# A change to a kernel

A Trainium2 kernel in raw Bass. Each change is traced through the code before it is run; then its result is given, and at the end why.

## The inputs

From the reference program:

~~~python
kernel_name = 'mk_early_fusion_d2_tok_img768_r4_3024fa'
~~~

The reference program's inputs, by name, type and shape:

~~~text
x: float32 [16, 3, 128, 128]
txt: float32 [16, 32, 192]
L0_tok_ln_weight: float32 [3840]
L0_tok_ln_bias: float32 [3840]
L0_tok_proj_weight: float32 [192, 3840]
L0_tok_proj_bias: float32 [192]
L0_attn_W_reduce: float32 [192, 96]
L0_attn_b_reduce: float32 [96]
L0_attn_W_qkv: float32 [96, 288]
L0_attn_b_qkv: float32 [288]
L0_attn_W_proj: float32 [96, 192]
L0_attn_b_proj: float32 [192]
L0_ffn_w_router: float32 [192, 8]
L0_ffn_wi: float32 [8, 192, 768]
L0_ffn_wo: float32 [8, 768, 192]
L1_attn_w_qkv: float32 [576, 192]
L1_attn_w_proj: float32 [192, 192]
L1_attn_b_proj: float32 [192]
L1_ffn_slot_params: float32 [192, 8, 4]
L1_ffn_scale: float32 []
L1_ffn_W_down: float32 [8, 192, 24]
L1_ffn_b_down: float32 [8, 24]
L1_ffn_W_up: float32 [8, 24, 192]
L1_ffn_b_up: float32 [8, 192]
~~~

## The kernel

This version passes the check below. Parts that the changes do not touch are left out, as marked.

~~~python
from contextlib import ExitStack
import concourse.bass as bass
from concourse import mybir
ALU = mybir.AluOpType
ACT = mybir.ActivationFunctionType
F32 = mybir.dt.float32
AX_X = mybir.AxisListType.X
AX_XY = mybir.AxisListType.XY
B, C, IMG, PATCH = 16, 3, 128, 16
SIDE = IMG // PATCH
IMG_TOK = SIDE * SIDE
TXT_TOK = 32
N = IMG_TOK + TXT_TOK
D = 192
HD = D // 2
PAIRS = B // 2
PATCH_DIM = PATCH * PATCH * 5 * C
K_IN = C * PATCH * PATCH
K_HALO = C * 4 * PATCH
KT_IN = K_IN // 128
KT = KT_IN + 2
HALO2 = K_HALO - 128
W_TILES = 5 * KT_IN + 1
J, NB, QB = 4, 3, 32
TOK = NB * 128
TILES = J * NB
# ... lines 27 to 31 left out
E, F = 8, 768
S = 2 * N
CAP = int(2 * 1.25 * S / E)
PADCAP = 64
FT = F // 128
SLOTS = PAIRS * CAP
DT = D - 128
WI_COLS = F + FT // 2 * 128
NW = 3
# ... lines 41 to 46 left out
CONSTS = [("ident", 128), ("ones", 128), ("tri", 96), ("l1mask", 96), ("iota", CAP), ("vmask", 32),
          ("upmask", 2 * NS), ("rev", E), ("mult", KT), ("headmask", GRP)]
# ... lines 49 to 52 left out
CONST_W = _at
W_CHUNKS = (0, 5, 15, 25, W_TILES)
ATTN0_DMAS = 9
LAYER1_DMAS = 9
# ... lines 57 to 62 stand in the diff
    with ExitStack() as ctx:
        def sb(name, shape, dt=F32):
            return ctx.enter_context(nc.sbuf_tensor("sb_" + name, shape, dt))
        sems = {}
        def sem(name):
            if name not in sems:
                sems[name] = ctx.enter_context(nc.semaphore(name))
            return sems[name]
        def need(eng, name, count):
            if count > 0:
                eng.wait_ge(sem(name), count)
        PS = ctx.enter_context(nc.psum_tensor("banks", [128, 8, 512], F32))
        cst = sb("cst", [128, CONST_W])
        def const(name, rows=128):
            a, w = CONST_AT[name]
            return cst[0:rows, a:a + w]
        ident = const("ident")
# ... lines 80 to 85 stand in the diff
        w_space = sb("w_tok_e_out", [128, PAIRS * E // 2, D])
        w_tok = w_space[:, 0:W_TILES]
        w_tok2 = sb("w_tok2", [HALO2, D])
        ln_w = sb("ln_w", [128, W_TILES + 1])
        ln_b = sb("ln_b", [128, W_TILES + 1])
        x_space = sb("tok_xeT", [128, 2 * E * PAIRS * CAP + 16])
        nx = KT * 128
# ... lines 93 to 99 stand in the diff
        tok_stat = sb("tok_stat", [128, 2, 8])
        tok_mid = sb("tok_mid", [128, 2, D])
        w_red = sb("w_red", [HD, 2, C1])
        b_red = sb("b_red", [C1, 1])
# ... lines 104 to 125 left out
        xn2 = sb("xn2", [128, J, NB, D])
# ... lines 127 to 129 left out
        r_sum = sb("r_first_sum", [128, J, E])
# ... lines 131 to 135 left out
        onehot = turn_space[:, 0:2 * NB * E * CAP].rearrange("t (q b s) -> t q b s", q=2, b=NB)
# ... lines 137 to 139 left out
        xeT = x_space[:, 0:2 * ne].rearrange("k (a e g c) -> k a e g c", a=2, e=E, g=PAIRS)
        wi_sl = sb("wi_sl", [128, NW, WI_COLS])
# ... lines 142 to 179 left out
        def flip(dst, src):
            rows = src.shape[0]
# ... lines 182 to 188 left out
        def _(sp):
            def load_images(n):
                q = n % 4
                if n >= 4:
                    sp.wait_ge(sem("tok_ps"), n - 3)
                sp.dma_start(x_k[:, q, 0:KT - 1], xin[n]).then_inc(sem(f"x_in{q}"), 16)
                sp.dma_start(x_k[0:HALO2, q, KT - 1], xhalo[n]).then_inc(sem(f"x_in{q}"), 16)
            def load_expert(e):
# ... lines 197 to 199 left out
                sp.dma_start(wi_sl[0:HD, q, 0:F], wi[e, :, 0]).then_inc(sem(f"wexp_in{q}"), 16)
                sp.dma_start(wi_sl[HD:128, q, 0:F], wi[e, 0:128 - HD, 1]).then_inc(sem(f"wexp_in{q}"), 16)
# ... lines 202 to 215 left out
            sp.dma_start(h[:, :, 2], txt.rearrange("(j b) t d -> (b t) j d", j=J)).then_inc(sem("txt_in"), 16)
# ... lines 217 to 220 left out
            for dst, src in [(w_red[:], wred), (b_red[:], bred), (w_qkv0[0:C1], wqkv0),
# ... lines 222 to 224 left out
                sp.dma_start(dst, src).then_inc(sem("attn0_in"), 16)
# ... lines 226 to 230 left out
            for dst, src in [(w_q1[:], wq1), (w_kv1[:], wkv1), (w_proj1[0:HD], wproj1),
# ... lines 232 to 234 left out
                sp.dma_start(dst, src).then_inc(sem("layer1_in"), 16)
# ... lines 236 to 239 left out
            for j in range(J):
# ... lines 241 to 246 left out
        def _(gp):
            def add_power(dst, var, rows, width, eps, n):
                own = p_var[0:rows, at[0]:at[0] + width]
                at[0] += width
                gp.tensor_scalar(own, var, eps, None, ALU.add).then_inc(sem("p_var"), 1)
                gp.wait_ge(sem("p_var"), n)
                return gp.tensor_tensor(dst, own, half[0:rows, 0:width], ALU.pow)
            at = [0]
            sets = [0]
            def then(ins):
                sets[0] += 1
# ... lines 258 to 263 stand in the diff
            then(gp.memset(masks[:], 0.0))
            then(gp.memset(prob[:], 0.0))
            then(gp.memset(xrT[C1:C1 + 1], 1.0))
            then(gp.memset(oT[C1:C1 + 1], 1.0))
            then(gp.memset(comb[:], 0.0))
            then(gp.memset(w_space[:, W_TILES:], 0.0))
            for b in range(4):
                then(gp.memset(qmask[QB * b:QB * b + QB, b:b + 1], 1.0))
            for a in (0, 64):
                then(gp.memset(masks[a:a + QB, 1, a:a + 64], 1.0))
                then(gp.memset(masks[a + QB:a + 64, 1, a + QB:a + 64], 1.0))
# ... lines 275 to 280 stand in the diff
            calls = [0]
            def token_scale(n):
                calls[0] += 1
                gp.wait_ge(sem("tok_var"), n + 1)
                add_power(tok_stat[:, n % 2, 4:5], tok_stat[:, n % 2, 3:4], 128, 1, LN_EPS, calls[0]
                          ).then_inc(sem("tok_rs"), 1)
            def norm_scale(name, j, dst, mv):
                calls[0] += 1
                gp.wait_ge(sem(name + "_mv"), NB * j + NB)
                add_power(dst[:], mv[:, :, 1], 128, NB, LN_EPS, calls[0]).then_inc(sem(name + "_rs"), 1)
            gp.wait_ge(sem("w_eff"), KT)
            gp.tensor_copy(w_eff[:, :, D], const("mult")).then_inc(sem("mult_ready"), 1)
# ... lines 293 to 304 left out
            for j in range(J):
                norm_scale("r", j, rs_r, mv_r)
            calls[0] += 1
            gp.wait_ge(sem("slot_ss"), 1)
            add_power(slot_s[:, 4], slot_s[:, 0], HD, 2 * PS_, 0.0, calls[0]).then_inc(sem("slot_rs"), 1)
            gp.wait_ge(sem("eo_ps"), 2 * E)
            gp.memset(o1T[HD:HD + 1, 0], 1.0).then_inc(sem("pads_zero"), 1)
            gp.wait_ge(sem("pads_zero"), 2)
            def soft_scale(j):
                gp.wait_ge(sem("s_var"), 2 * j + 2)
                gp.tensor_tensor(soft_st[:, 2:4].rearrange("t a b -> t (a b)"), soft_st[:, 0:2].rearrange("t a b -> t (a b)"),
                                 half[:, 0:2 * NB], ALU.pow).then_inc(sem("s_rs"), 1)
            for j in range(J):
                norm_scale("b", j, rs_b, mv_b)
            for j in range(J):
                soft_scale(j)
        @block.tensor
        def _(pe):
            def weight_sums():
# ... lines 324 to 330 left out
                nc.tensor.matmul(PS[:, 0, 0:D], ln_b[0:HALO2, W_TILES:W_TILES + 1].to_broadcast([HALO2, 128]), w_tok2[:],
                                 start=False, stop=True).then_inc(sem("bias_row_ps"), 1)
                pe.wait_ge(sem("cst_in"), 16)
                for t in range(KT):
                    pe.wait_ge(sem("w_eff"), t + 1)
                    rows = 128 if t < KT - 1 else HALO2
                    mm = nc.tensor.matmul(PS[:, 1, 0:D], ones[0:rows], w_eff[0:rows, t, 0:D], start=(t == 0), stop=(t == KT - 1))
                mm.then_inc(sem("col_sum_ps"), 1)
                pe.wait_ge(sem("mult_ready"), 1)
            def patches(n, rows_read=0, values_read=0):
                q, bank = n % 4, TOK_BANK[n]
# ... lines 342 to 344 left out
                need(pe, "a_vexp", values_read)
                for t in range(KT):
                    rows = 128 if t < KT - 1 else HALO2
                    nc.tensor.matmul(PS[:, bank, 0:D + 1], x_k[0:rows, q, t], w_eff[0:rows, t],
# ... lines 349 to 360 stand in the diff
                if j == 0:
                    pe.wait_ge(sem("bias_row"), 2)
                for blk in range(NB):
                    pe.wait_ge(sem("a_xn"), NB * j + blk + 1)
# ... lines 365 to 397 left out
            def scores(j):
# ... lines 399 to 404 left out
                for b in range(4):
                    for s in range(SEGS):
                        at = b * N + s * SEG
                        for g in range(NGRP):
                            rows = slice(g * 32, g * 32 + 32)
# ... lines 410 to 439 left out
            def turn_routed(j):
# ... lines 441 to 443 left out
                for blk in range(NB):
                    pe.wait_ge(sem("r_xn"), NB * j + blk + 1)
                    for kh in range(2):
                        mm = flip(PS[0:HD, 2 + kh, blk * 128:(blk + 1) * 128], xn2[:, j, blk, kh * HD:(kh + 1) * HD])
# ... lines 448 to 455 left out
            def count_choices(rd):
# ... lines 457 to 459 left out
                for blk in range(NB):
                    dst = PS[:, 3, TOK + blk * 4 * E:TOK + (blk + 1) * 4 * E].rearrange("t (j e) -> t j e", j=2)
                    for i, src in enumerate(range(NB)):
                        kind = 0 if src == blk else 1 if src < blk else 2
                        nc.tensor.matmul(dst, masks[:, kind], pairs[:, :, src], start=(i == 0), stop=False,
                                         skip_group_check=True)
# ... lines 466 to 490 stand in the diff
                q = e % NW
                pe.wait_ge(sem(f"wexp_in{q}"), 80 * (e // NW) + 80)
                for n in range(FT // 2):
# ... lines 494 to 508 stand in the diff
                    need(pe, "e_out", 4 * (e - 1) + 2 * hf + 2)
                    for pr in range(2):
                        for f in range(FT):
                            if hf == 0 and pr == 0:
                                pe.wait_ge(sem("hidT"), e * FT + f + 1)
                            for z in range(2):
                                g = hf * 4 + pr * 2 + z
                                mm = nc.tensor.matmul(PS[64 * z:64 * z + CAP, 4 + hf, pr * D:(pr + 1) * D],
                                                      hidT[:, e % 2, f, g * CAP:(g + 1) * CAP], wo_sl[:, q, f],
                                                      start=(f == 0), stop=(f == FT - 1), skip_group_check=True)
# ... lines 519 to 525 left out
            def combine(j, part):
                if j == 0:
                    pe.wait_ge(sem("combT"), TILES)
                elif j > 1:
                    pe.wait_ge(sem("moe_h"), 2 * j - 1 + part)
                if (j, part) == (3, 1):
                    pe.wait_ge(sem("b_knorm"), 1)
                for blk in ((0, 1), (2,))[part]:
                    for ep in range(E // 2):
                        if j == 0:
                            pe.wait_ge(sem("e_out"), 8 * ep + 8)
                        for hf in range(2):
                            rows = slice(64 * hf, 64 * hf + 64)
                            mm = nc.tensor.matmul(PS[rows, comb_bank(j, part), blk % 2 * D:(blk % 2 + 1) * D],
                                                  combT[:, NB * j + blk, ep, rows], e_out[:, 2 * j + hf, ep],
                                                  start=(ep == 0), stop=(ep == E // 2 - 1), skip_group_check=True)
# ... lines 542 to 569 left out
            def key_products(j):
# ... lines 571 to 575 left out
                for mh in range(2):
                    for blk in range(NB):
                        for b in range(4):
                            rows = slice(QB * b, QB * b + QB)
# ... lines 580 to 593 left out
            def linear_outputs(j):
# ... lines 595 to 598 left out
                for mh in range(2):
                    for b in range(4):
                        dst = PS[0:HD, 1 + mh, 0:TOK].rearrange("k (x b t) -> k b x t", x=NB, b=4)[:, b]
                        src = q1T[:, mh].rearrange("k (x b t) -> k b x t", x=NB, b=4)[:, b]
                        mm = nc.tensor.matmul(dst, kv_bd[:, b, mh], src, start=True, stop=True)
                mm.then_inc(sem("b_oT_ps"), 1)
            def linear_project(j, part):
# ... lines 606 to 610 left out
                for blk in ((0, 1), (2,))[part]:
                    for mh in range(2):
                        rows = HD + 1 - mh
# ... lines 614 to 617 left out
            def turn_soft(j):
                pe.wait_ge(sem("moe_h"), 2 * J)
# ... lines 620 to 625 left out
            def soft_logits(j):
# ... lines 627 to 632 left out
                for kh in range(2):
                    for b in range(4):
                        src = xsT[:, kh].rearrange("k (x b t) -> k b x t", x=NB, b=4)[:, b]
# ... lines 636 to 646 left out
            def soft_hidden(a, b):
                pe.wait_ge(sem("s_xtT"), b)
                if a == 0:
                    pe.wait_ge(sem("b_q1T"), J)
                    pe.wait_ge(sem("b_o1T"), J)
# ... lines 652 to 658 left out
            def slot_outputs(j):
                pe.wait_ge(sem("s_hidm"), 4 if j == J - 1 else 2)
                if j == 0:
                    pe.wait_ge(sem("b_h"), 2 * J)
                if j == 1:
                    pe.wait_ge(sem("s_xtT"), J)
# ... lines 665 to 669 left out
            def token_outputs(j):
                pe.wait_ge(sem("s_yt"), j + 1)
                pe.wait_ge(sem("s_cmbbd"), j + 1)
                if j == 0:
                    pe.wait_ge(sem("s_lgT"), J)
                    pe.wait_ge(sem("s_dexp"), J)
                need(pe, "y_added", 2 * j - 2)
                banks = ((5, 6), (2, 4))[j % 2]
# ... lines 678 to 766 left out
            weigh_values(3, 1)
            weigh_values(3, 2)
            project(3)
            turn_routed(2)
# ... lines 771 to 787 stand in the diff
                    turn_comb(2 * e - 2)
                    turn_comb(2 * e - 1)
                expert_outer(e)
            pe.wait_ge(sem("layer1_in"), 16 * LAYER1_DMAS)
# ... lines 792 to 860 left out
            token_outputs(3)
        @block.scalar
        def _(act):
            act.preload_act_table_set("natural_log_exp_and_others")
# ... lines 865 to 873 stand in the diff
                nc.scalar.copy(xnT[:], PS[0:HD, 0:2, 0:TOK]).then_inc(sem("a_xnT"), 1)
            def keep_reduced(j):
                act.wait_ge(sem("a_xr_ps"), j + 1)
                need(act, "a_v_ps", 4 * j)
                nc.scalar.activation(xrT[0:C1, 0:TOK], PS[0:C1, 0, 0:TOK], ACT.Identity, bias=b_red[:]
                                     ).then_inc(sem("a_xrT"), 1)
            def keep_queries(j):
                act.wait_ge(sem("a_q_ps"), j + 1)
                need(act, "a_s_ps", j)
                nc.scalar.copy(qT[:, 0:TOK], PS[0:C1, 1, 0:TOK]).then_inc(sem("a_qT"), 1)
            def keep_keys(j):
                act.wait_ge(sem("a_k_ps"), j + 1)
                need(act, "a_s_ps", j)
                hm = const("headmask", C1)
                for r in range(GRP):
                    nc.scalar.activation(k_exp[:, r], PS[0:C1, 0, 0:TOK], ACT.Copy, scale=hm[:, r:r + 1]
                                         ).then_inc(sem("a_kexp"), 1)
            def keep_values(j, b):
# ... lines 892 to 894 left out
                nc.scalar.copy(v_exp[:, j % 2, b].rearrange("k s c -> k (s c)"), PS[:, V_BANK[b % 2], 0:SEGS * C1]
                               ).then_inc(sem("a_vexp"), 1)
            def exp_scores(j):
                act.wait_ge(sem("a_sub"), j + 1)
                pr = prob[:, j % 2].rearrange("t g b r k -> t (g b r) k")[:, :, 0:SEG]
                nc.scalar.activation(pr, pr, ACT.Exp, scale=SCALE0).then_inc(sem("a_exp"), 1)
            def keep_weights(j, g):
# ... lines 902 to 904 left out
                nc.scalar.copy(probT[:, g].rearrange("k b t -> k (b t)"), PS[:, 2 + g % 2, 0:512]).then_inc(sem("a_probT"), 1)
            def keep_outputs(j):
                act.wait_ge(sem("a_oT_ps"), j + 1)
                need(act, "a_proj_ps", j)
                nc.scalar.copy(oT[0:C1].rearrange("c (x b t) -> c x b t", x=NB, b=4),
                               PS[0:C1, 3, 0:TOK].rearrange("c (b x t) -> c x b t", b=4, x=NB)).then_inc(sem("a_oT"), 1)
            def keep_routed(j):
                act.wait_ge(sem("r_xnT_ps"), j + 1)
                need(act, "r_logit_ps", j)
                nc.scalar.copy(xn2T[:], PS[0:HD, 2:4, 0:TOK]).then_inc(sem("r_xnT"), 1)
            def keep_logits(j):
                act.wait_ge(sem("r_logit_ps"), j + 1)
                nc.scalar.copy(logits[:, NB * j:NB * j + NB].rearrange("t b e -> t (b e)"), PS[:, 2, TOK:TOK + NB * E]
                               ).then_inc(sem("r_logit"), 1)
# ... lines 919 to 931 stand in the diff
                    act.wait_ge(sem("hid_ps"), e * FT + f + 1)
                    nc.scalar.activation(hidT[:, e % 2, f], PS[:, HID_BANKS[(e * (FT // 2) + f // 2) % 2][f % 2], 0:SLOTS], ACT.Relu
                                         ).then_inc(sem("hidT"), 1)
            def keep_comb(i):
                act.wait_ge(sem("combT_ps"), i + 1)
                nc.scalar.copy(combT[:, i].rearrange("s e t -> s (e t)"), PS[:, 6 + i % 2, 0:512]).then_inc(sem("combT"), 1)
            def keep_linear_inputs(j):
# ... lines 939 to 941 left out
                nc.scalar.copy(xnT[:], PS[0:HD, 0:2, 0:TOK]).then_inc(sem("b_xnT"), 1)
            def keep_keys_values(j, blk):
# ... lines 944 to 947 left out
                nc.scalar.copy(kv1[:, blk], PS[:, 2 + blk, 0:2 * D]).then_inc(sem("b_kv"), 1)
            def keep_linear_queries(j):
                act.wait_ge(sem("b_q_ps"), j + 1)
                need(act, "b_oT_ps", j)
                nc.scalar.copy(q1T[:], PS[0:HD, 0:2, 0:TOK]).then_inc(sem("b_q1T"), 1)
            def keep_linear_outputs(j):
                act.wait_ge(sem("b_oT_ps"), j + 1)
                need(act, "b_proj_ps", 2 * j)
                nc.scalar.copy(o1T[0:HD], PS[0:HD, 1:3, 0:TOK]).then_inc(sem("b_o1T"), 1)
            def keep_soft_inputs(j):
                act.wait_ge(sem("s_xsT_ps"), j + 1)
                need(act, "s_log_ps", j)
                for kh in range(2):
                    ins = nc.scalar.copy(xsT[:, kh], PS[0:HD, (7, 5)[kh], 0:TOK])
# ... lines 962 to 975 left out
            def gelu_slots(part, a, b):
                act.wait_ge(sem("s_hid_ps"), part + 1)
# ... lines 978 to 1043 left out
            keep_weights(3, 0)
            keep_weights(3, 1)
            keep_weights(3, 2)
            keep_outputs(3)
# ... lines 1048 to 1063 stand in the diff
                    keep_comb(2 * e - 2)
                    keep_comb(2 * e - 1)
            act.wait_ge(sem("layer1_in"), 16 * LAYER1_DMAS)
            keep_linear_inputs(0)
# ... lines 1068 to 1109 left out
        def _(ve):
            def fold_weights():
# ... lines 1112 to 1114 left out
                for t in range(KT - 1):
                    shifts = range(5 * t, 5 * t + 5) if t < KT_IN else range(5 * t, 5 * t + 1)
                    for k in shifts:
# ... lines 1118 to 1120 left out
                        if k == shifts[0]:
                            ins = ve.tensor_scalar(dst, w_tok[:, k], ln_w[:, k:k + 1], None, ALU.mult)
                        else:
                            ve.wait_ge(sem("fold"), n)
                            ins = ve.scalar_tensor_tensor(dst, w_tok[:, k], ln_w[:, k:k + 1], dst, ALU.mult, ALU.add)
# ... lines 1126 to 1131 left out
                ve.tensor_scalar(w_eff[0:HALO2, KT - 1, 0:D], w_tok2[:], ln_w[0:HALO2, W_TILES:W_TILES + 1], None,
                                 ALU.mult).then_inc(sem("w_eff"), 1)
                ve.wait_ge(sem("bias_row_ps"), 1)
                ve.wait_ge(sem("tokbias_in"), 16)
                ve.tensor_tensor(bias_row[:], PS[:, 0, 0:D], tok_bias[:], ALU.add).then_inc(sem("bias_row"), 1)
                ve.wait_ge(sem("col_sum_ps"), 1)
                ve.tensor_copy(col_sum[:], PS[:, 1, 0:D]).then_inc(sem("bias_row"), 1)
                ve.wait_ge(sem("bias_row"), 2)
# ... lines 1140 to 1146 stand in the diff
                ve.wait_ge(sem("tok_ps"), n + 1)
                ve.tensor_scalar(st[:, 0:1], ps[:, D:D + 1], -1.0 / PATCH_DIM, None, ALU.mult).then_inc(sem("tok_m"), 1)
                ve.wait_ge(sem("tok_m"), 2 * n + 1)
                ve.tensor_tensor(st[:, 2:3], st[:, 0:1], st[:, 0:1], ALU.mult).then_inc(sem("tok_m"), 1)
                ve.scalar_tensor_tensor(tok_mid[:, n % 2], col_sum[:], st[:, 0:1], ps[:, 0:D], ALU.mult, ALU.add
                                        ).then_inc(sem("tok_mid"), 1)
                ve.wait_ge(sem("tok_m"), 2 * n + 2)
                ve.scalar_tensor_tensor(st[:, 3:4], ps[:, 200:201], 1.0 / PATCH_DIM, st[:, 2:3], ALU.mult, ALU.subtract
                                        ).then_inc(sem("tok_var"), 1)
            def token_write(n):
# ... lines 1157 to 1159 left out
                for p in range(2):
                    for blk in range(2):
                        rows = slice(64 * p + QB * blk, 64 * p + QB * blk + QB)
                        to = slice(QB * (2 * q + p), QB * (2 * q + p) + QB)
                        ve.scalar_tensor_tensor(h[to, j, blk], tok_mid[rows, n % 2], tok_stat[rows, n % 2, 4:5], bias_row[rows],
                                                ALU.mult, ALU.add).then_inc(sem("h_tok"), 1)
# ... lines 1166 to 1173 left out
            def normalize(name, j, dst, mv, scale):
                for blk in range(NB):
                    ve.tensor_scalar(dst[:, blk], h[:, j, blk], mv[:, blk, 0:1], scale[:, blk:blk + 1], ALU.subtract, ALU.mult
# ... lines 1177 to 1186 left out
            def head_values():
                ve.wait_ge(sem("attn0_in"), 16 * ATTN0_DMAS)
                ve.tensor_tensor(w_v4[:].rearrange("c r (g k) -> c r g k", g=NGRP),
                                 w_qkv0[:, 2 * C1:3 * C1].rearrange("c (g k) -> c g k", g=NGRP).unsqueeze(1)
                                 .to_broadcast([C1 + 1, GRP, NGRP, 32]),
                                 v_mask[:].unsqueeze(2).to_broadcast([C1 + 1, GRP, NGRP, 32]), ALU.mult).then_inc(sem("w_v4"), 1)
# ... lines 1193 to 1197 left out
            def score_max(j):
                ve.wait_ge(sem("a_s_ps"), j + 1)
                ve.tensor_reduce(smax[:], score_view(), AX_X, ALU.max).then_inc(sem("a_max"), 1)
# ... lines 1201 to 1206 left out
            def score_norm(j):
                ve.wait_ge(sem("a_exp"), j + 1)
                ve.tensor_reduce(ssum[:], prob_view(j), AX_X, ALU.add).then_inc(sem("a_sum"), 1)
# ... lines 1210 to 1214 left out
            def add_attention(j):
# ... lines 1216 to 1218 left out
                ve.tensor_tensor(h[:, j, 2], h[:, j, 2], PS[:, 3, 0:D], ALU.add).then_inc(sem("a_h"), 1)
# ... lines 1220 to 1226 left out
            def then(ins):
                steps[0] += 1
                ins.then_inc(sem("r_step"), 1)
                ve.wait_ge(sem("r_step"), steps[0])
# ... lines 1231 to 1235 left out
            def choose(rd):
                lg, first, second = parts(rd)
                rev = const("rev").unsqueeze(1).to_broadcast([128, 2 * NB, E])
                ve.wait_ge(sem("r_logit"), 2 * rd + 2)
                then(ve.tensor_reduce(r_top[:, 0], lg, AX_X, ALU.max))
                ve.tensor_tensor(r_e[:, 0], lg, wide(r_top[:, 0]), ALU.subtract).then_inc(sem("r_shift"), 1)
                def pick(src, best, dst):
                    then(ve.tensor_tensor(r_e[:, 2], src, wide(best), ALU.is_equal))
                    then(ve.tensor_tensor(r_e[:, 2], r_e[:, 2], rev, ALU.mult))
                    then(ve.tensor_reduce(r_top[:, 1], r_e[:, 2], AX_X, ALU.max))
                    return ve.tensor_tensor(dst, r_e[:, 2], wide(r_top[:, 1]), ALU.is_equal)
                then(pick(lg, r_top[:, 0], first))
                then(ve.scalar_tensor_tensor(r_e[:, 3], first, -3e38, lg, ALU.mult, ALU.add))
                ve.tensor_reduce(r_sum[:, 2 * rd:2 * rd + 2], first.rearrange("t (j b) e -> t j e b", j=2), AX_X, ALU.add
                                 ).then_inc(sem("r_choice"), 1)
                then(ve.tensor_reduce(r_top[:, 2], r_e[:, 3], AX_X, ALU.max))
                pick(r_e[:, 3], r_top[:, 2], second).then_inc(sem("r_choice"), 1)
                ve.wait_ge(sem("r_choice"), 2 * rd + 2)
            def gates(rd):
                a = 2 * NB * rd
                lg, first, second = parts(rd)
                ve.wait_ge(sem("r_exp"), rd + 1)
                then(ve.tensor_reduce(r_top[:, 3], r_e[:, 1], AX_X, ALU.add))
                then(ve.reciprocal(r_top[:, 4], r_top[:, 3]))
                then(ve.tensor_tensor(r_e[:, 3], r_e[:, 1], wide(r_top[:, 4]), ALU.mult))
                then(ve.tensor_tensor(r_e[:, 2], first, second, ALU.add))
                then(ve.tensor_tensor(gate_of[:, a:a + 2 * NB], r_e[:, 3], r_e[:, 2], ALU.mult))
            def place(rd):
                a = 2 * NB * rd
                first, second = choice[:, a:a + 2 * NB, 0:E], choice[:, a:a + 2 * NB, E:]
# ... lines 1266 to 1268 left out
                then(ve.tensor_tensor(four(r_e[:, 2]), four(first), count[:, :, :, 0:E], ALU.mult))
                ve.tensor_tensor(four(r_e[:, 3]), four(second), count[:, :, :, E:], ALU.mult).then_inc(sem("r_counted"), 1)
                ve.wait_ge(sem("r_counted"), rd + 1)
                then(ve.scalar_tensor_tensor(slot_of[:, a:a + 2 * NB], r_e[:, 2], -1.0, r_e[:, 3], ALU.add, ALU.add))
            iota = const("iota").unsqueeze(1).to_broadcast([128, E, CAP])
# ... lines 1274 to 1283 stand in the diff
                ve.wait_ge(sem("slot_step"), 1)
                ve.tensor_reduce(slot_s[:, 3].rearrange("k (a s) -> k a s", a=2),
                                 slot_sq[:].rearrange("k a (n s) -> k a s n", n=NS), AX_X, ALU.add).then_inc(sem("slot_step"), 1)
                ve.wait_ge(sem("slot_step"), 2)
                ve.tensor_scalar(slot_s[:, 0], slot_s[:, 3], TINY, None, ALU.max).then_inc(sem("slot_ss"), 1)
                ve.wait_ge(sem("slot_rs"), 1)
                ve.tensor_tensor(slot_s[:, 5], slot_s[:, 3], slot_s[:, 4], ALU.mult).then_inc(sem("slot_step"), 1)
                ve.wait_ge(sem("slot_step"), 3)
                ve.tensor_scalar(slot_s[:, 1], slot_s[:, 5], L2_EPS, None, ALU.add).then_inc(sem("slot_step"), 1)
# ... lines 1293 to 1295 left out
                ve.tensor_scalar(slot_s[:, 5], slot_s[:, 2], l_scale[:], None, ALU.mult).then_inc(sem("slot_step"), 1)
                ve.wait_ge(sem("slot_step"), 6)
                for a in range(2):
                    ve.tensor_tensor(slot_n[:, a].rearrange("k (n s) -> k n s", n=NS),
                                     slot_raw[:, a].rearrange("k (n s) -> k n s", n=NS),
                                     slot_s[:, 5, a * PS_:(a + 1) * PS_].unsqueeze(1).to_broadcast([HD, NS, PS_]), ALU.mult
                                     ).then_inc(sem("slot_n"), 1)
            def build_comb(i):
# ... lines 1304 to 1306 left out
                cm = comb[:, i % 2, :, 0:CAP]
                ve.tensor_tensor(cm, iota, slots_of(i), ALU.is_equal).then_inc(sem("comb_hot"), 1)
                ve.wait_ge(sem("comb_hot"), i + 1)
                ve.tensor_tensor(cm, cm, gate_of[:, i].unsqueeze(2).to_broadcast([128, E, CAP]), ALU.mult).then_inc(sem("comb"), 1)
            def keep_expert(e):
                if e == 0:
                    ve.wait_ge(sem("pads_zero"), 1)
                for hf in range(2):
                    ve.wait_ge(sem("eo_ps"), 2 * e + hf + 1)
                    for z in range(2):
                        ve.tensor_copy(e_out[64 * (e % 2):64 * (e % 2) + CAP, hf * 4 + z:hf * 4 + z + 3:2, e // 2],
                                       PS[64 * z:64 * z + CAP, 4 + hf, 0:2 * D].rearrange("s (g d) -> s g d", g=2)
                                       ).then_inc(sem("e_out"), 1)
            def add_experts(j, part):
                ve.wait_ge(sem("moe_ps"), 2 * j + part + 1)
# ... lines 1322 to 1325 left out
                else:
                    ve.tensor_tensor(h[:, j, 2], h[:, j, 2], PS[:, comb_bank(j, 1), 0:D], ALU.add).then_inc(sem("moe_h"), 1)
# ... lines 1328 to 1339 left out
            def query_norms(j):
                ve.wait_ge(sem("b_q1T"), j + 1)
                for mh in range(2):
                    ve.tensor_reduce(den[:, 0, 4 * mh:4 * mh + 4], q1T[:, mh].rearrange("k (x b t) -> k b x t", x=NB, b=4),
                                     AX_XY, ALU.add, apply_absolute_value=True).then_inc(sem("b_den"), 1)
                ve.wait_ge(sem("b_den"), 5 * j + 2)
                ve.tensor_scalar(den[:, 1], den[:, 0], L1_EPS, None, ALU.max).then_inc(sem("b_den"), 1)
            def norm_products(j):
# ... lines 1348 to 1353 left out
                ve.tensor_tensor(den[:, 5], den[:, 3], den[:, 4], ALU.mult).then_inc(sem("b_den"), 1)
            def scale_queries(j):
                ve.wait_ge(sem("b_den"), 5 * j + 5)
                for mh in range(2):
                    qv = q1T[:, mh].rearrange("k (x b t) -> k x b t", x=NB, b=4)
                    by = den[:, 5, 4 * mh:4 * mh + 4].unsqueeze(1).unsqueeze(3).to_broadcast([HD, NB, 4, QB])
                    ve.tensor_tensor(qv, qv, by, ALU.mult).then_inc(sem("b_qs"), 1)
# ... lines 1361 to 1366 left out
            def add_linear(j, part):
                ve.wait_ge(sem("b_proj_ps"), 2 * j + part + 1)
# ... lines 1369 to 1371 left out
                else:
                    ve.tensor_tensor(h[:, j, 2], h[:, j, 2], PS[:, 4, 0:D], ALU.add).then_inc(sem("b_h"), 1)
            def soft_moments(j):
# ... lines 1375 to 1377 left out
                ve.tensor_scalar(soft_st[:, 0], mv_s[:, :, 1], LN_EPS, None, ALU.add).then_inc(sem("s_var"), 1)
# ... lines 1379 to 1392 left out
            def soft_max(j):
                ve.wait_ge(sem("s_log_ps"), j + 1)
                ve.tensor_reduce(d_st[:, 0:1], PS[:, 6, 192:288], AX_X, ALU.max, negate=True).then_inc(sem("s_dmax"), 1)
                ve.transpose(cmb[:].rearrange("t b s -> t (b s)"), PS[:, 6, 192:288]).then_inc(sem("s_lgT"), 1)
                ve.wait_ge(sem("s_lgT"), j + 1)
                ve.tensor_reduce(c_st[:, 0], cmb[:], AX_X, ALU.max).then_inc(sem("s_soft"), 1)
# ... lines 1399 to 1402 left out
            def slot_weights(j):
# ... lines 1404 to 1406 left out
                ve.tensor_scalar(dspT[:], dspT[:], d_st[:, 2:3], None, ALU.mult).then_inc(sem("s_soft"), 1)
# ... lines 1408 to 1411 left out
                ve.tensor_tensor(dsp_bd[:], dsp[:].unsqueeze(2).to_broadcast([128, NB, 4, NP]),
                                 by_batch.to_broadcast([128, NB, 4, NP]), ALU.mult).then_inc(sem("s_dspbd"), 1)
            def token_weights(j):
                ve.wait_ge(sem("s_cexp"), j + 1)
                ve.tensor_reduce(c_st[:, 1], cmb[:], AX_X, ALU.add).then_inc(sem("s_soft"), 1)
# ... lines 1417 to 1424 left out
                ve.tensor_tensor(cmb_bd[:, j], cmbT[:].unsqueeze(2).to_broadcast([128, NB, 4, QB]),
                                 by_batch.to_broadcast([128, NB, 4, QB]), ALU.mult).then_inc(sem("s_cmbbd"), 1)
            def keep_own(part, a, b):
                upm = const("upmask", HD)
                for mh in range(2):
                    ve.wait_ge(sem("s_gelu"), 2 * part + mh + 1)
                    hv = hidS[:, mh, a * 128:b * 128].rearrange("k (b n s) -> k b n s", n=NS, s=PS_)
                    own = upm[:, mh * NS:(mh + 1) * NS].unsqueeze(1).unsqueeze(3).to_broadcast([HD, (b - a) * 4, NS, PS_])
                    ve.tensor_tensor(hv, hv, own, ALU.mult).then_inc(sem("s_hidm"), 1)
            def add_up_bias(j):
                ve.wait_ge(sem("s_yt_ps"), j + 1)
                ve.tensor_tensor(y_t[:, j], PS[:, (3, 7)[j % 2], 0:D], b_up[:], ALU.add).then_inc(sem("s_yt"), 1)
            def add_soft(j):
                banks = ((5, 6), (2, 4))[j % 2]
# ... lines 1439 to 1442 left out
                ve.tensor_tensor(h[:, j, 2], h[:, j, 2], PS[:, banks[1], 0:D], ALU.add).then_inc(sem("y_added"), 1)
# ... lines 1444 to 1496 left out
            add_attention(3)
            route_moments(3)
            route_norm(3)
            place(0)
# ... lines 1501 to 1510 stand in the diff
            for e in range(E):
                keep_expert(e)
                if e < 5:
                    build_comb(2 * e + 2)
# ... lines 1515 to 1593 left out
def constants():
# ... lines 1595 to 1608 left out
    m[:KT_IN] = np.tile((1 + inner[:, None] + inner[None, :]).reshape(-1), C).reshape(KT_IN, 128)
# ... lines 1610 to 1681 left out
~~~

## The check

Each version is built for the chip and then run in the instruction-level simulator with its race detector on. The run must end, and the outputs must be finite and agree with the reference within bounds. A version can fail by a data race, a semaphore race, a deadlock, NaN or inf, wrong values, a read of memory that it has not written, or a refusal by the build. The simulator fills memory that was never written with NaN and refuses most reads of bytes that still belong to an earlier tile.

## Change 1, to the kernel above

~~~diff
--- before.py
+++ after.py
@@ -57,6 +57,8 @@
 TOK_BANK = (4, 5, 4, 6, 4, 4, 4, 4)
 V_BANK = (1, 4)
 DISP_BANKS = ((0, 1), (4, 5), (6, 7))
+DISP_USE = (0, 1, 3, 5)
+TAIL_USE = (2, 4)
 HID_BANKS = ((0, 1), (2, 3))
 def build(nc, xin, xhalo, txt, wtok, wtok2, lnw, lnb, tokbias, consts, wred, bred, wqkv0, bqkv0, wproj0, bproj0,
           wrouter, wi, wo, wq1, wkv1, wproj1, bproj1, slots, lscale, wdown, bdown, wup, bup, out):
@@ -80,6 +82,7 @@
         ones = const("ones")
         h = sb("h", [128, J, NB, D])
         half = sb("half", [128, 8])
+        root_half = sb("root_half", [128, 2])
         masks = sb("count_masks", [128, 4, 128])
         qmask = sb("qmask", [128, 4])
         p_var = sb("p_var", [128, 8 + 3 * NB * J + 2 * PS_])
@@ -93,7 +96,8 @@
         x_k = x_space[:, 0:4 * nx].rearrange("k (q t n) -> k q t n", q=4, t=KT)
         x_sq = x_space[:, 4 * nx:6 * nx].rearrange("k (q t n) -> k q t n", q=2, t=KT)
         w_eff = x_space[:, 6 * nx:6 * nx + KT * (D + 1)].rearrange("k (t n) -> k t n", t=KT)
-        x_fold = sb("x_fold", [128, 2, 2, 128])
+        x_fold = sb("x_fold", [128, 2, 128])
+        root = sb("root_mult", [128, 2])
         tok_bias = sb("tok_bias", [128, D])
         bias_row = sb("bias_row", [128, D])
         col_sum = sb("col_sum", [128, D])
@@ -258,6 +262,8 @@
                 ins.then_inc(sem("setup"), 1)
                 gp.wait_ge(sem("setup"), sets[0])
             then(gp.memset(half[:], -0.5))
+            then(gp.memset(root_half[:], 0.5))
+            then(gp.memset(x_k[HALO2:128, :, KT - 1], 0.0))
             then(gp.memset(xrT[:], 0.0))
             then(gp.memset(qT[:], 0.0))
             then(gp.memset(qmask[:], 0.0))
@@ -275,6 +281,7 @@
                 then(gp.memset(masks[a:a + QB, 2, a + QB:a + 64], 1.0))
                 then(gp.memset(masks[a:a + 64, 3, a:a + 64], 1.0))
             gp.wait_ge(sem("cst_in"), 16)
+            gp.tensor_tensor(root[:], const("mult")[:, 0:2], root_half[:], ALU.pow).then_inc(sem("root_mult"), 1)
             for a in (0, 64):
                 then(gp.tensor_copy(masks[a:a + 64, 0, a:a + 64], const("tri", 64)[:, 0:64]))
             gp.sem_inc(sem("pads_zero"), 1)
@@ -349,12 +356,8 @@
                                      start=(t == 0), stop=(t == KT - 1))
             def square_sums(n):
                 pe.wait_ge(sem("x_fold"), n + 1)
-                squares = [(x_fold[:, n % 2, 0], 0, 128), (x_fold[:, n % 2, 1], 1, 128), (x_sq[:, n % 2, KT_IN], KT_IN, 128),
-                           (x_sq[0:HALO2, n % 2, KT - 1], KT - 1, HALO2)]
-                for i, (lhs, t, rows) in enumerate(squares):
-                    mm = nc.tensor.matmul(PS[:, TOK_BANK[n], 200:201], lhs, const("mult")[0:rows, t:t + 1],
-                                          start=(i == 0), stop=(i == len(squares) - 1))
-                mm.then_inc(sem("tok_ps"), 1)
+                nc.tensor.matmul(PS[:, TOK_BANK[n], 200:201], x_fold[:, n % 2], ones[:, 0:1], start=True, stop=True
+                                 ).then_inc(sem("tok_ps"), 1)
             def turn_inputs(j):
                 need(pe, "a_kexp", GRP * j)
                 need(pe, "a_vexp", 4 * j - 1)
@@ -466,25 +469,36 @@
                     mm = nc.tensor.matmul(dst[:, :, E:], masks[:, 3], r_sum[:, 2 * rd:2 * rd + 2], start=False, stop=True,
                                           skip_group_check=True)
                 mm.then_inc(sem("r_count_ps"), 1)
-            def dispatch(j, part):
-                use = 2 * j + part
+            def dispatch(j):
+                use = DISP_USE[j]
                 banks = DISP_BANKS[use % 3]
-                need(pe, "xeT", 2 * (use - 3) + 2)
-                if use < 2:
+                if use < 3:
                     pe.wait_ge(sem("a_kexp"), GRP * J)
                     pe.wait_ge(sem("a_vexp"), 4 * J)
-                if use == 1 or use == 2:
+                need(pe, "xeT", (0, 0, 2, 8)[j])
+                need(pe, "xeT_turned", (0, 0, 0, 4)[j])
+                for blk in range(NB):
+                    pe.wait_ge(sem("onehot"), NB * j + blk + 1)
+                    for hf in range(2):
+                        rows = slice(64 * hf, 64 * hf + 64)
+                        mm = nc.tensor.matmul(PS[:, banks[hf], 0:E * CAP], xn2[rows, j, blk, 0:128], onehot[rows, j % 2, blk],
+                                              start=(blk == 0), stop=(blk == NB - 1), skip_group_check=True)
+                mm.then_inc(sem("disp_ps"), 1)
+            def dispatch_tails(p):
+                use = TAIL_USE[p]
+                banks = DISP_BANKS[use % 3]
+                if p == 0:
                     pe.wait_ge(sem("a_sub"), J)
+                else:
+                    pe.wait_ge(sem("xeT"), 4)
                 for blk in range(NB):
-                    if part == 0:
-                        pe.wait_ge(sem("onehot"), NB * j + blk + 1)
-                    for z in range(1 + part):
-                        cols = slice(128, D) if part else slice(0, 128)
-                        outs = slice(z * DT, (z + 1) * DT) if part else slice(0, 128)
+                    for z in range(2):
+                        if blk == 0:
+                            pe.wait_ge(sem("onehot"), NB * (2 * p + z) + NB)
                         for hf in range(2):
                             rows = slice(64 * hf, 64 * hf + 64)
-                            mm = nc.tensor.matmul(PS[outs, banks[hf], 0:E * CAP], xn2[rows, j, blk, cols],
-                                                  onehot[rows, j % 2, blk], start=(blk == 0), stop=(blk == NB - 1),
+                            mm = nc.tensor.matmul(PS[z * DT:(z + 1) * DT, banks[hf], 0:E * CAP], xn2[rows, 2 * p + z, blk, 128:D],
+                                                  onehot[rows, z, blk], start=(blk == 0), stop=(blk == NB - 1),
                                                   skip_group_check=True)
                 mm.then_inc(sem("disp_ps"), 1)
             def expert_inner(e):
@@ -494,15 +508,19 @@
                     step = e * (FT // 2) + n
                     banks = HID_BANKS[step % 2]
                     need(pe, "hidT", 2 * (step - 2) + 2)
-                    for z in range(2):
-                        f = 2 * n + z
-                        nc.tensor.matmul(PS[:, banks[z], 0:SLOTS], wi_sl[:, q, f * 128:(f + 1) * 128],
-                                         xeT[:, 0, e].rearrange("k g c -> k (g c)"), start=True, stop=False)
-                    for z in range(2):
-                        rows = slice(z * DT, (z + 1) * DT)
-                        nc.tensor.matmul(PS[:, banks[z], 0:SLOTS], wi_sl[rows, q, F + n * 128:F + (n + 1) * 128],
-                                         xeT[rows, 1, e].rearrange("k g c -> k (g c)"), start=False, stop=True
-                                         ).then_inc(sem("hid_ps"), 1)
+                    for whole in ((True, False) if n % 2 == 0 else (False, True)):
+                        first = whole == (n % 2 == 0)
+                        for z in range(2):
+                            f = 2 * n + z
+                            rows = slice(z * DT, (z + 1) * DT)
+                            if whole:
+                                lhs, rhs = wi_sl[:, q, f * 128:(f + 1) * 128], xeT[:, 0, e]
+                            else:
+                                lhs, rhs = wi_sl[rows, q, F + n * 128:F + (n + 1) * 128], xeT[rows, 1, e]
+                            mm = nc.tensor.matmul(PS[:, banks[z], 0:SLOTS], lhs, rhs.rearrange("k g c -> k (g c)"),
+                                                  start=first, stop=not first)
+                            if not first:
+                                mm.then_inc(sem("hid_ps"), 1)
             def expert_outer(e):
                 q = e % NW
                 for hf in range(2):
@@ -771,17 +789,16 @@
             count_choices(0)
             route_logits(2)
             turn_routed(3)
-            dispatch(0, 0)
+            dispatch(0)
             route_logits(3)
-            dispatch(0, 1)
-            dispatch(1, 0)
+            dispatch(1)
+            dispatch_tails(0)
             count_choices(1)
-            dispatch(1, 1)
-            dispatch(2, 0)
-            dispatch(2, 1)
-            dispatch(3, 0)
-            dispatch(3, 1)
-            pe.wait_ge(sem("xeT"), 4 * J)
+            dispatch(2)
+            dispatch_tails(1)
+            dispatch(3)
+            pe.wait_ge(sem("xeT"), 16)
+            pe.wait_ge(sem("xeT_turned"), 8)
             for e in range(E):
                 expert_inner(e)
                 if 0 < e < 7:
@@ -865,9 +882,11 @@
             def squares(n):
                 act.wait_ge(sem(f"x_in{n % 4}"), 32 * (n // 4) + 32)
                 need(act, "tok_ps", n - 1)
-                nc.scalar.activation(x_sq[:, n % 2, 0:KT - 1], x_k[:, n % 4, 0:KT - 1], ACT.Square)
-                nc.scalar.activation(x_sq[0:HALO2, n % 2, KT - 1], x_k[0:HALO2, n % 4, KT - 1], ACT.Square
-                                     ).then_inc(sem("x_sq"), 1)
+                if n == 0:
+                    act.wait_ge(sem("root_mult"), 1)
+                for c in range(2):
+                    nc.scalar.activation(x_sq[:, n % 2, c:KT_IN:2], x_k[:, n % 4, c:KT_IN:2], ACT.Square, scale=root[:, c:c + 1])
+                nc.scalar.activation(x_sq[:, n % 2, KT_IN:], x_k[:, n % 4, KT_IN:], ACT.Square).then_inc(sem("x_sq"), 1)
             def keep_inputs(j):
                 act.wait_ge(sem("a_xnT_ps"), j + 1)
                 need(act, "a_xr_ps", j)
@@ -919,13 +938,20 @@
             def exp_routes(rd):
                 act.wait_ge(sem("r_shift"), rd + 1)
                 nc.scalar.activation(r_e[:, 1], r_e[:, 0], ACT.Exp).then_inc(sem("r_exp"), 1)
-            def keep_dispatched(j, part):
-                use = 2 * j + part
-                act.wait_ge(sem("disp_ps"), use + 1)
+            def dispatched(bank, rows):
+                return PS[rows, bank, 0:E * CAP].rearrange("k (e c) -> k e c", e=E)
+            def keep_dispatched(j):
+                act.wait_ge(sem("disp_ps"), DISP_USE[j] + 1)
                 for hf in range(2):
-                    nc.scalar.copy(xeT[:, part, :, 2 * j + hf],
-                                   PS[:, DISP_BANKS[use % 3][hf], 0:E * CAP].rearrange("k (e c) -> k e c", e=E)
+                    nc.scalar.copy(xeT[:, 0, :, 2 * j + hf], dispatched(DISP_BANKS[DISP_USE[j] % 3][hf], slice(0, 128))
                                    ).then_inc(sem("xeT"), 1)
+            def keep_tails(p):
+                act.wait_ge(sem("disp_ps"), TAIL_USE[p] + 1)
+                for hf in range(2):
+                    for z in range(2):
+                        rows = slice(z * DT, (z + 1) * DT)
+                        nc.scalar.copy(xeT[rows, 1, :, 4 * p + 2 * z + hf], dispatched(DISP_BANKS[TAIL_USE[p] % 3][hf], rows)
+                                       ).then_inc(sem("xeT"), 1)
             def keep_hidden(e):
                 need(act, "eo_ps", 2 * (e - 1))
                 for f in range(FT):
@@ -1048,16 +1074,14 @@
             keep_routed(2)
             keep_logits(2)
             keep_routed(3)
-            keep_dispatched(0, 0)
+            keep_dispatched(0)
             keep_logits(3)
             exp_routes(1)
-            keep_dispatched(0, 1)
-            keep_dispatched(1, 0)
-            keep_dispatched(1, 1)
-            keep_dispatched(2, 0)
-            keep_dispatched(2, 1)
-            keep_dispatched(3, 0)
-            keep_dispatched(3, 1)
+            keep_dispatched(1)
+            keep_tails(0)
+            keep_dispatched(2)
+            keep_tails(1)
+            keep_dispatched(3)
             for e in range(E):
                 keep_hidden(e)
                 if 0 < e < 7:
@@ -1140,7 +1164,7 @@
             def fold_squares(n):
                 ve.wait_ge(sem("x_sq"), n + 1)
                 need(ve, "tok_ps", n - 1)
-                ve.tensor_reduce(x_fold[:, n % 2], x_sq[:, n % 2, 0:KT_IN].rearrange("k (t c) n -> k c n t", c=2), AX_X, ALU.add
+                ve.tensor_reduce(x_fold[:, n % 2], x_sq[:, n % 2].rearrange("k t n -> k n t"), AX_X, ALU.add
                                  ).then_inc(sem("x_fold"), 1)
             def token_rows(n):
                 ps, st = PS[:, TOK_BANK[n]], tok_stat[:, n % 2]
@@ -1274,10 +1298,17 @@
             def slots_of(i):
                 return slot_of[:, i].unsqueeze(2).to_broadcast([128, E, CAP])
             def mark_slots(j):
-                need(ve, "disp_ps", 2 * (j - 1))
+                need(ve, "disp_ps", (0, 0, 3, 3)[j])
                 for blk in range(NB):
                     ve.tensor_tensor(onehot[:, j % 2, blk].rearrange("t (e c) -> t e c", e=E), iota, slots_of(NB * j + blk),
                                      ALU.is_equal).then_inc(sem("onehot"), 1)
+            def turn_tails(p):
+                ve.wait_ge(sem("disp_ps"), TAIL_USE[p] + 1)
+                for hf in range(2):
+                    for z in range(2):
+                        bank = PS[z * DT:(z + 1) * DT, DISP_BANKS[TAIL_USE[p] % 3][hf], 0:E * CAP]
+                        ve.tensor_copy(xeT[(1 - z) * DT:(2 - z) * DT, 1, :, 4 * p + 2 * z + hf],
+                                       bank.rearrange("k (e c) -> k e c", e=E)).then_inc(sem("xeT_turned"), 1)
             def slot_norms():
                 ve.wait_ge(sem("layer1_in"), 16 * LAYER1_DMAS)
                 ve.tensor_tensor(slot_sq[:], slot_raw[:], slot_raw[:], ALU.mult).then_inc(sem("slot_step"), 1)
@@ -1501,10 +1532,12 @@
             mark_slots(0)
             mark_slots(1)
             choose(1)
+            turn_tails(0)
             gates(1)
             place(1)
             mark_slots(2)
             mark_slots(3)
+            turn_tails(1)
             slot_norms()
             build_comb(0)
             build_comb(1)
~~~

### Trace

1. Hunks in order.
- Constants: `DISP_USE = (0, 1, 3, 5)` and `TAIL_USE = (2, 4)` index `DISP_BANKS`.
- New SBUF `root_half` and `root` [128,2]. `x_fold` shrinks from [128,2,2,128] to [128,2,128].
- GpSimd setup: memsets of `root_half` and of `x_k[HALO2:128, :, KT - 1]`. After `cst_in`, a pow writes `root` and raises `root_mult`.
- `square_sums`: four matmuls become one, against `ones[:, 0:1]`.
- `dispatch(j, part)` splits into `dispatch(j)` and `dispatch_tails(p)`, with new waits on `xeT` and `xeT_turned`.
- `expert_inner`: the matmul order alternates with n.
- The PE and ACT call lists are reordered; VE's gains `turn_tails(0)` and `turn_tails(1)`. `squares`, `fold_squares`, `keep_dispatched`, `keep_tails`, `mark_slots` and `turn_tails` are changed or new.

2. Sizes: N=96, S=192, CAP=60, SLOTS=480, KT_IN=6, KT=8, HALO2=64, DT=64. `x_space` has 7696 columns: `x_k` 0:4096, `x_sq` 4096:6144, `w_eff` 6144:7688, and `xeT` 0:7680 over them. SBUF shrinks by about 1 KiB per partition (`x_fold`) and gains 16 bytes.

3. Is the square sum still the same number? Before, the even tiles and the odd tiles below `KT_IN` were folded apart and weighted by `mult` columns 0 and 1, and tiles 6 and 7 by columns 6 and 7. `np.tile(... , C).reshape(KT_IN, 128)` gives 256 values per channel, so tiles 0, 2, 4 share column 0 and tiles 1, 3, 5 share column 1. `scale=root[:, c:c + 1]` with Square gives mult·x². The values 1+inner+inner look positive, so pow 0.5 is finite. Tiles 6 and 7 are now unscaled, needing mult 1. The lines filling those rows are left out; `range(5 * t, 5 * t + 1)` gives a halo tile one weight tile, so each halo pixel counts once, which agrees with 1.

4. Does anything read unwritten bytes of `x_k` tile 7? `squares` now reads all 128 rows of `x_k[:, n % 4, KT_IN:]`. Rows 0:64 come from the `xhalo` DMA and rows 64:128 from the memset covering all four q. The memset passes through `then`, whose `gp.wait_ge(sem("setup"), sets[0])` finishes it; then GpSimd raises `root_mult`, and ACT waits on that at n=0. Later n follow on ACT's FIFO. Reloads at n=4..7 write rows 0:64 only, so the zeros stay. `root_half` is finished by the same `then`, and `mult` by `cst_in`.

5. Can the new ACT wait block? It needs the setup memsets and `cst_in`. `load_images(4)` needs `tok_ps` 1, and tokens already needed `mult_ready`, which GpSimd raises only after the same `cst_in` wait. No new circle appears. Whether another engine waits on `setup` by count lies in omitted lines.

6. Slot reuse for the squares. n=0,1: no wait. n=2: ACT needs `tok_ps` 1, so `square_sums(0)` ran, which waited `x_fold` 1, so fold 0 had read `x_sq` slot 0. n=7 needs `tok_ps` 6, which is item 5, same slot. The fold overwrites `x_fold[:, n % 2]` under the same count, after the matmul of n-2. Only the last of three ACT instructions increments; the Trainium skill's PSUM page calls the ScalarE queue strict FIFO. The reduce views [128,8,128] as k n t and gives [128,128], matching the output.

7. Dispatch counts. PE order is uses 0, 1, 2, 3, 4, 5 with banks (0,1), (4,5), (6,7), (0,1), (4,5), (6,7), and `disp_ps` 1..6. ACT raises `xeT`: 2, 4, 8 (tails 0), 10, 14 (tails 1), 16. VE raises `xeT_turned`: 4, 8.
- use 3 over use 0's banks: waits `xeT` 2, matching `keep_dispatched(0)`.
- use 4 over use 1: waits `xeT` 4.
- use 5 over use 2: waits `xeT` 8 and turned 4, so both readers are done.
- Experts wait 16 and 8, which are exactly the totals.

8. Use 1 lost its `a_sub` wait, formerly for banks (4,5). Can scores still be being read there? `dispatch(1)` waits `onehot` 4, from `mark_slots(1)` on VE. VE's score work for j=3 precedes `add_attention(3)`, which precedes `mark_slots`. PE itself has also passed `project(3)`, which depends on the exponentials made after `a_sub`. Ordered, so that closes.

9. `onehot` reuse: `mark_slots(2)` and `mark_slots(3)` both wait `disp_ps` 3, after dispatch 0, dispatch 1 and tails 0, the readers of slots 0 and 1. Tails 1 wait `onehot` 9 and 12.

10. Deadlock walk. VE marks 0 and 1, then `choose(1)` needs `r_logit` 4. ACT reaches `keep_logits(3)` after `keep_dispatched(0)`, which needs `disp_ps` 1, and that needs `onehot` 3, beside `a_kexp` and `a_vexp`, which ACT raises earlier. PE then does `route_logits(3)`, `dispatch(1)` and tails 0 before `count_choices(1)`. `turn_tails(0)` needs `disp_ps` 3, already reachable. ACT passes `exp_routes(1)` on `r_shift` 2 from inside `choose(1)`. `place(1)` needs the count PE issues after tails 0. `turn_tails(1)` needs `disp_ps` 5, met by marks 2 and 3 issued before it. No cycle.

11. Tail data. Bank rows z·64 hold features 128:192 of j=2p+z, using `onehot[rows, z, blk]`, and z = j%2. ACT writes `xeT[rows z, 1, :, 4p+2z+hf]`, where 4p+2z+hf = 2j+hf. VE writes the same columns into rows (1-z). Both halves are filled for all eight g, with no overlap between writers. VE moving 64 partitions from PSUM to SBUF starts on a quadrant boundary, as `keep_expert` does. The two z groups start in one bank but on different quadrants, which the PSUM page calls independent; the two hf row tiles write different banks.

12. VE overwrites `x_space` columns 3840 on. The old readers are PE matmuls of `w_eff` and `x_k`, before `disp_ps` 3 on PE; VE's own folds; and ACT squares, covered by `x_sq`. Closed.

13. `keep_tails` and `turn_tails` both wait on the same `disp_ps` and read the same banks and quadrants from ACT and VE, with nothing between them. The Trainium skill's PSUM page says reads against reads on one bank × quadrant collide on silicon. Would the check count that? Two reads leave no conflicting data and a race detector orders writes; yet bank conflicts are named in the check, so this stays open as the main risk.

14. `expert_inner`. n=0: `first` holds for whole, so whole starts and tails stop. n=1: tails start with K=64 and M=128, covering all four quadrants, and whole stops. n=2 is as n=0. Each bank gets one start and one stop, with `hid_ps` raised at the stop, z=0 then 1, matching `e * FT + f + 1`. The z tails sit in different row tiles and different banks. Banks at step-2 are guarded by `hidT`.

15. Weighing: counts, indices, slot reuse and operands all close. The riskiest new access is the VE read in `turn_tails` beside ACT's; against PE's overwriting it is closed by `need(pe, "xeT_turned", (0, 0, 0, 4)[j])`, while against ACT it is read beside read. The forecast is a pass, with a bank conflict as the alternative.

Verdict before the run: it passes the check (chance of passing: 77 in 100).

### Result

The version failed with a data race.

~~~text
PsumBankConflict: PSUM bank conflict (core 0): Activation READ(banks) and the earlier DVE READ(banks) both use PSUM bank 6, partitions 0-31, and nothing orders them: the earlier instruction is DVE instruction #248 and engine Activation is only synchronized with DVE instructions through #236.
Prior Instruction I-3654 : DVE TensorCopy wait:S[disp_ps]>=3 out=[dt.float32@sb_tok_xeT_set+496384:[[7696, 64], [480, 8], [1, 60]]] in=[dt.float32@banks_set+3072:[[4096, 64], [1, 480]]]  update:S[xeT_turned]++1
Current Instruction I-2950 : ACT TensorCopy wait:S[disp_ps]>=3 out=[dt.float32@sb_tok_xeT_set+3840:[[7696, 64], [480, 8], [1, 60]]] in=[dt.float32@banks_set+3072:[[4096, 64], [1, 480]]]  update:S[xeT]++1
~~~

## Trying a fix

Step 13 found this: `turn_tails(0)`, DVE #248 and I-3654, and `keep_tails(0)`, I-2950, both read bank 6 after only `disp_ps` 3. `turn_tails(1)` repeats it on banks 4 and 5. Each pair needs an order; waiting for `xeT` in `turn_tails` covers both.

~~~diff
--- before.py
+++ after.py
@@ -1305,4 +1305,5 @@
             def turn_tails(p):
                 ve.wait_ge(sem("disp_ps"), TAIL_USE[p] + 1)
+                ve.wait_ge(sem("xeT"), (8, 14)[p])
                 for hf in range(2):
                     for z in range(2):
~~~

The totals 8 and 14 are reached by the last copies of `keep_tails(0)` and `keep_tails(1)`, so all DVE tail reads follow them. ACT reaches 8 without `mark_slots(2)`, and 14 needs only `onehot` up to 12, raised before `turn_tails(1)`, so no cycle appears. PE already waits for both readers before it overwrites. The remaining risk is a second fault in the reordered matmuls or a left-out line. Chance of passing: 88 in 100.

The patched version passed the check.

The run confirms that the added `xeT` wait satisfies the check at both tail uses; the patched version was not run on a chip. It cures the fault but orders more than needed: all four VectorE copies follow all four ScalarE copies, so their reads of different banks or quadrants cannot overlap either. The forecast's "needs only `onehot` up to 12" is false: `exp_routes(1)` also needs `r_shift` 2, raised earlier in `choose(1)`.

## Why change 1 failed

The deciding rule is in the message and on the Trainium skill's PSUM page: two engines on one bank and quadrant at once collide, even read against read. A shared `disp_ps` wait orders each read after the matmuls, but neither read after the other.

Before the change `keep_dispatched` alone copied the dispatch results, on ScalarE's own queue. A chip would be harmed if the reads overlap: that page measured `PSUM_COLLISION` for a ScalarE read with a VectorE read, mostly with wrong data. This kernel on a chip is not run.

The trace in hindsight. Step 13 found the exact pair and then failed to close it: "Two reads leave no conflicting data and a race detector orders writes". That was assumed of the checker without support, and the run refuted it. Its remark that "bank conflicts are named in the check" is also false of the printed check, which lists a data race and no bank conflict.

Step 15 then listed this as the main risk, yet named a closing line, `need(pe, "xeT_turned", (0, 0, 0, 4)[j])`, which orders only PE's later overwrite. Against the ScalarE read it offered only "read beside read", which is no ordering.

Step 11 checked the two writers' SBUF halves for overlap and did not ask the same of their PSUM sources.

To carry over. When a change lets ScalarE and VectorE both evacuate a PSUM result after one shared wait, list bank and quadrant for each engine's reads; unordered reads of the same pair are a conflict even though neither writes PSUM. The same listing applies to any two of TensorE, ScalarE and VectorE, for reads and writes alike.
